# A change to a kernel

A Trainium2 kernel in raw Bass. Each change is traced through the code before it is run; then its result is given, and at the end why.

## The inputs

The reference program's inputs, by name, type and shape:

~~~text
x: float32 [4, 512, 128]
ctx_512: float32 [4, 77, 64]
g_xattn: float32 [4]
g_ffn: float32 [4]
L0_xattn_Wq: float32 [128, 128]
L0_xattn_bq: float32 [128]
L0_xattn_Wk: float32 [64, 128]
L0_xattn_bk: float32 [128]
L0_xattn_Wv: float32 [64, 128]
L0_xattn_bv: float32 [128]
L0_xattn_Wo: float32 [128, 128]
L0_xattn_bo: float32 [128]
L0_ffn_w1: float32 [512, 128]
L0_ffn_b1: float32 [512]
L0_ffn_w2: float32 [128, 512]
L0_ffn_b2: float32 [128]
L0_ffn_gamma: float32 [128]
L0_ffn_beta: float32 [128]
L1_xattn_ln1_g: float32 [128]
L1_xattn_ln1_b: float32 [128]
L1_xattn_ln2_g: float32 [128]
L1_xattn_ln2_b: float32 [128]
L1_xattn_a1_wq: float32 [16, 128, 32]
L1_xattn_a1_wk: float32 [16, 128, 32]
L1_xattn_a1_wv: float32 [16, 128, 32]
L1_xattn_a1_li1_w: float32 [512, 128]
L1_xattn_a1_li1_b: float32 [128]
L1_xattn_a1_lnx_g: float32 [128]
L1_xattn_a1_lnx_b: float32 [128]
L1_xattn_a1_lny_g: float32 [128]
L1_xattn_a1_lny_b: float32 [128]
L1_xattn_a1_ln3_g: float32 [128]
L1_xattn_a1_ln3_b: float32 [128]
L1_xattn_a1_li2_w: float32 [128, 512]
L1_xattn_a1_li2_b: float32 [512]
L1_xattn_a1_li3_w: float32 [512, 128]
L1_xattn_a1_li3_b: float32 [128]
L1_xattn_a2_wq: float32 [16, 128, 32]
L1_xattn_a2_wk: float32 [16, 64, 32]
L1_xattn_a2_wv: float32 [16, 64, 32]
L1_xattn_a2_li1_w: float32 [512, 128]
L1_xattn_a2_li1_b: float32 [128]
L1_xattn_a2_lnx_g: float32 [128]
L1_xattn_a2_lnx_b: float32 [128]
L1_xattn_a2_lny_g: float32 [64]
L1_xattn_a2_lny_b: float32 [64]
L1_xattn_a2_ln3_g: float32 [128]
L1_xattn_a2_ln3_b: float32 [128]
L1_xattn_a2_li2_w: float32 [128, 512]
L1_xattn_a2_li2_b: float32 [512]
L1_xattn_a2_li3_w: float32 [512, 128]
L1_xattn_a2_li3_b: float32 [128]
L1_ffn_Wq: float32 [16, 8, 128]
L1_ffn_bq: float32 [16, 8]
L1_ffn_Wk: float32 [16, 8, 128]
L1_ffn_bk: float32 [16, 8]
L1_ffn_Wv: float32 [16, 8, 128]
L1_ffn_bv: float32 [16, 8]
L1_ffn_We: float32 [8, 128, 128]
L1_ffn_be: float32 [8, 128]
L1_ffn_Wsw: float32 [8, 128]
L1_ffn_bsw: float32 [8]
L1_ffn_gamma: float32 [128]
L1_ffn_beta: float32 [128]
L2_xattn_Wq: float32 [128, 128]
L2_xattn_bq: float32 [128]
L2_xattn_Wk: float32 [64, 128]
L2_xattn_bk: float32 [128]
L2_xattn_Wv: float32 [64, 128]
L2_xattn_bv: float32 [128]
L2_ffn_rW1: float32 [128, 256]
L2_ffn_rb1: float32 [256]
L2_ffn_rW2: float32 [256, 4]
L2_ffn_rb2: float32 [4]
L2_ffn_We1: float32 [4, 128, 512]
L2_ffn_be1: float32 [4, 512]
L2_ffn_We2: float32 [4, 512, 128]
L2_ffn_be2: float32 [4, 128]
L3_xattn_Wq: float32 [128, 128]
L3_xattn_Wkv: float32 [256, 64]
L3_xattn_Wo: float32 [128, 128]
L3_ffn_Wqkv: float32 [384, 128]
L3_ffn_bqkv: float32 [384]
L3_ffn_Wo: float32 [128, 128]
L3_ffn_bo: float32 [128]
L3_ffn_g1: float32 [128]
L3_ffn_be1: float32 [128]
L3_ffn_g2: float32 [128]
L3_ffn_be2: float32 [128]
L3_ffn_Wg: float32 [8, 128]
L3_ffn_W1: float32 [8, 128, 512]
L3_ffn_b1: float32 [8, 512]
L3_ffn_W2: float32 [8, 512, 128]
L3_ffn_b2: float32 [8, 128]
~~~

## The kernel

This version passes the check below. Parts that the changes do not touch are left out, as marked.

~~~python
from contextlib import ExitStack
import concourse.bass as bass
import numpy as np
from concourse import mybir
F32 = mybir.dt.float32
BF16 = mybir.dt.bfloat16
ALU = mybir.AluOpType
ACT = mybir.ActivationFunctionType
AX = mybir.AxisListType
B, S, D = 4, 512, 128
C, KC = 64, 77
HEADS = 16
# ... lines 13 to 89 left out
def program(nc, xT, ctxT, const, packs, l2w, w1, w2, out, tables):
    ctx = ExitStack()
    with ctx:
# ... lines 93 to 96 left out
        ps = ctx.enter_context(nc.psum_tensor("ps", [128, 8, 512], F32))
# ... lines 98 to 100 left out
        def scb(i):
            return PSB[2 + i]
        def aux(u):
            return PSB[6 + u]
        ncst = sum(n for _, n in CONST)
# ... lines 106 to 112 left out
        for g, items in GROUPS.items():
            wt[g] = sb("w_" + g, [128, sum(c for _, _, c in items)])
# ... lines 115 to 119 left out
        identb = sb("identb", [128, 128], BF16)
        w1q = sb("w1q", [128, 512], BF16)
# ... lines 122 to 176 left out
        VECTOR = Steps(sem("vector_steps"), tables[2])
# ... lines 178 to 202 left out
        def rbank(x):
            return scb(x % 3)
# ... lines 205 to 344 left out
        def _(sp):
# ... lines 346 to 377 left out
                first_matrix(k)
            sp.wait_ge(answered, 16 * TILES)
            for n in range(B):
                sp.dma_start(big[:, n, :].rearrange("p (t d) -> p t d", t=4),
                             answers[512 * n:512 * n + 512, :].rearrange("(t p) d -> p t d", p=128))\
                    .then_inc(gathered[n], 16)
            for n in range(B):
                sp.wait_ge(*VECTOR["out", n])
                sp.dma_start(out[:, 512 * n:512 * n + 512], x_of(n)).then_inc(stored, 16)
            sp.wait_ge(stored, 16 * B)
        @block.gpsimd
        def _(pool):
            def turn(n):
                pool.wait_ge(turn_ended, 4 * n)
                pool.sem_inc(clearing, 1)
                for steps in ALL:
                    pool.sem_clear(steps.sem)
                pool.sem_clear(l2_loaded)
                pool.sem_inc(turn_begins, 1)
            def keep():
                for n in range(32):
                    j = ktile_of(n)
                    diag = prob(n)[:, :, 128 * j:128 * j + 128]
                    pool.wait_ge(*TENSOR["a1", "den", n])
                    pool.affine_select(diag, diag, pattern=[[0, 4], [-1, 128]], compare_op=ALU.is_gt, fill=0.0,
                                       base=0, channel_multiplier=1).then_inc(*POOL.did("a1", "mask", n))
            def columns_of_ones():
                pool.wait_ge(*TENSOR["a1", "AV", 31])
                for u in U:
                    own = vt[:] if u == 0 else vt1
                    for h in (0, 1):
                        ins = pool.tensor_copy(own[:, :, 256 * h:256 * h + 256],
                                               K["col8"][:, 256 - 256 * h:512 - 256 * h].unsqueeze(1).to_broadcast([128, 4, 256]))
                    ins.then_inc(*POOL.did("l1f", "ones", u))
            def keep_past():
                for n in range(32):
                    j = n % 4
                    diag = prob(n)[:, :, 128 * j:128 * j + 128]
                    pool.wait_ge(*SCALAR["l1f", "exp", n, 3])
                    pool.affine_select(diag, diag, pattern=[[0, 4], [1, 128]], compare_op=ALU.is_ge, fill=0.0,
                                       base=0, channel_multiplier=-1).then_inc(*POOL.did("l1f", "mask", n))
            def ones_beside(tag, free):
                for u in U:
                    if free:
                        pool.wait_ge(*TENSOR[free, u])
                    for h in (0, 1):
                        ins = pool.tensor_copy(vx[:, u, 256 * h:256 * h + 256], K["col8"][0:KC, 256 - 256 * h:512 - 256 * h])
                    ins.then_inc(*POOL.did(tag, "ones", u))
            turn(1)
            with pool.Fori(0, TURNS) as t:
                ones_beside("l0x", None)
                keep()
                columns_of_ones()
                keep_past()
                ones_beside("l3x", "l2x y")
                turn(t + 2)
                POOL.n = 0
            pool.memset(shares, 0.0).then_inc(*POOL.did("l3f zeros"))
            for i in range(B):
                pool.wait_ge(*VECTOR["l3f qkv", "q", i])
                pool.wait_ge(*VECTOR["l3f qkv", "k", 3])
                if i >= 2:
                    pool.wait_ge(*TENSOR["l3f S", i - 2])
                for j in (2, 3):
                    ins = pool.tensor_tensor(prods(i, j), qT[:, 0, i, :], keyed(j), ALU.mult)
                ins.then_inc(*POOL.did("l3f prod", i))
            pool.wait_ge(*TENSOR["l3f S", 3])
            for k in (3, 5, 15):
                ins = pool.memset(table(k), 0.0)
            ins.then_inc(*POOL.did("moe zeros"))
            pool.wait_ge(filled, 32)
            for i in range(16):
                pool.wait_ge(*VECTOR["moe where"])
                pool.wait_ge(*SCALAR["moe tokens", i // 4] if i < 15 else SCALAR["moe token tile"])
                pool.indirect_dma_start(by_expert, bass.IndirectOffsetOnAxis(ap=where[:, i:i + 1], axis=0), tokens(i),
                                        None).then_inc(scattered, 16)
            for k in range(TILES):
                pool.wait_ge(*VECTOR["moe answer", k])
                pool.indirect_dma_start(answers, bass.IndirectOffsetOnAxis(ap=token_of(k), axis=0), answer(k), None)\
                    .then_inc(answered, 16)
# ... lines 458 to 463 stand in the diff
                    pe.matmul(lin(u), K["centre"], src(u), start=True, stop=True).then_inc(*TENSOR.did(tag, "c", u))
# ... lines 465 to 470 stand in the diff
                    if h and h[0] == "R":
                        pe.wait_ge(*VECTOR[tag, "max", h[1], h[2]])
                    elif h and h[0] == "turned":
                        pe.wait_ge(*SCALAR[tag, "shift", h[1]])
                    elif h:
                        pe.wait_ge(*SCALAR[tag, "exp", h[1], h[2]])
                def rowscores(u, a):
                    i, hf = a // 2, a % 2
                    x = cplace("R", u, a)
                    free(x)
                    if a == 0:
                        pe.wait_ge(*VECTOR[tag, "kv", u])
                        pe.wait_ge(*VECTOR[tag, "q", u])
                    for b in (0, 1):
                        c = 2 * hf + b
                        at = slice(32 * c, 32 * c + 32)
                        if dh == 8:
                            mm = pe.matmul(PSB[cbank(x) + b][:, 0:4 * KC], qT[at, u, 0, 128 * i:128 * i + 128],
                                           kt[at, u].rearrange("p k t -> p (k t)"), start=True, stop=True,
                                           tile_position=(32 * c, 0))
                        else:
                            mm = pe.matmul(PSB[cbank(x) + b][:, 0:4 * KC], qT[:, u, c, 128 * i:128 * i + 128],
                                           apart(u)[:, c], start=True, stop=True)
                    mm.then_inc(*TENSOR.did(tag, "R", u, a))
                def turned(u):
                    x = cplace("turned", u)
                    pe.wait_ge(*VECTOR[tag, "cut", u])
                    free(x)
                    for i in range(4):
                        mm = pe.transpose(PSB[cbank(x)].bitcast(BF16)[:, 128 * i:128 * i + 128],
                                          cut[:, i].rearrange("p c r -> p (c r)"), identb[:])
                    mm.then_inc(*TENSOR.did(tag, "turned", u))
                def colscores(u, a):
                    k, hf = a // 2, a % 2
                    x = cplace("T", u, a)
                    free(x)
                    if a == 0:
                        pe.wait_ge(*SCALAR[tag, "shift", u])
                    for less in (False, True):
                        for b in (0, 1):
                            c = 2 * hf + b
                            at = slice(32 * c, 32 * c + 32)
                            keys = minus[at, k:k + 1].to_broadcast([32, KC]) if less else kt[at, u, k, :]
                            query = shift[at, u, :] if less else qT[at, u, 0 if dh == 8 else k, :]
                            mm = pe.matmul(PSB[cbank(x) + b][0:KC, :], keys, query, start=not less, stop=less,
                                           tile_position=(32 * c, 0))
                    mm.then_inc(*TENSOR.did(tag, "T", u, a))
                def sums(u, k):
                    if dh == 8:
                        return
                    pe.wait_ge(*SCALAR[tag, "exp", u, 2 * k + 1])
                    if u and k == 0:
                        pe.wait_ge(*SCALAR[tag, "den", 0])
                    for c in range(4):
                        mm = pe.matmul(PSB[1][32 * c:32 * c + 32, :],
                                       K["col8"][0:KC, 128 * k + 32 * c:128 * k + 32 * c + 32], cprob(u, k)[:, c, :],
                                       start=k == 0, stop=k == 3, tile_position=(0, 32 * c), skip_group_check=True)
                    mm.then_inc(*TENSOR.did(tag, "den", u, k))
                def values(u, k):
                    if dh == 8:
                        pe.wait_ge(*SCALAR[tag, "exp", u, 2 * k + 1])
                        if u and k % 2 == 0:
                            pe.wait_ge(*SCALAR[tag, "kept", 0, k // 2])
                    elif u or k:
                        pe.wait_ge(*SCALAR[tag, "o", u if k else 0, (k - 1) % 4])
                    for c in range(4):
                        at = 128 * k + 32 * c
                        mm = pe.matmul(PSB[k // 2 if dh == 8 else 0][32 * c:32 * c + 32, :], vx[:, u, at:at + 32],
                                       cprob(u, k)[:, c, :], start=dh == 32 or k % 2 == 0, stop=dh == 32 or k % 2 == 1,
                                       tile_position=(0, 32 * c), skip_group_check=True)
                    mm.then_inc(*TENSOR.did(tag, "AV", u, k))
                def heads(u, hf):
                    x = 34 + u
                    if hf == 0:
                        free_late(x)
                    pe.wait_ge(*SCALAR[tag, "kept", u, hf])
                    to = PSB[cbank(x)][:, 0:64].rearrange("p (i c k) -> p i c k", i=4, c=4)
                    source = (xn if hf == 0 else sq)[:, u, :]
                    for i in range(4):
                        mm = pe.matmul(to[:, i, :, 2 * hf:2 * hf + 2], source[:, 128 * i:128 * i + 128],
# ... lines 551 to 601 left out
            def attend():
# ... lines 603 to 616 left out
                def turned(Q):
# ... lines 618 to 620 left out
                    for i in range(4):
                        mm = pe.transpose(rbank(x).bitcast(BF16)[:, 128 * i:128 * i + 128],
                                          cut[:, i].rearrange("p c r -> p (c r)"), identb[:])
# ... lines 624 to 689 left out
            def attend_past(token_values, logits):
# ... lines 691 to 704 left out
                def diagonals(p, h):
                    x, lo = pplace(p, h), 128 * ktile_past(p)
                    for b in (0, 1):
                        mm = pe.matmul(PSB[pbank(x) + b][:, lo:lo + 128], identb[:], beyond[:], start=False, stop=True)
                    mm.then_inc(*TENSOR.did("l1f", "R", p, h))
                def turned(Q):
# ... lines 711 to 714 left out
                    for i in range(4):
                        mm = pe.transpose(PSB[pbank(x)].bitcast(BF16)[:, 128 * i:128 * i + 128],
                                          cut[:, i].rearrange("p c r -> p (c r)"), identb[:])
# ... lines 718 to 752 left out
                def heads(u, hf):
                    bank = 3 - 2 * u
                    pe.wait_ge(*(VECTOR["l1f", "raised", 7] if u == 0 else VECTOR["l1f", "later", 0]))
                    pe.wait_ge(*SCALAR["l1f", "kept", 2 * u + hf])
                    to = PSB[bank][:, 0:64].rearrange("p (i c k) -> p i c k", i=4, c=4)
# ... lines 758 to 761 left out
                def spread_out(tag, u, bank):
                    pe.wait_ge(*VECTOR["l1f", tag, u])
                    for i in range(4):
                        mm = pe.matmul(PSB[bank][:, 128 * i:128 * i + 128], xn[:, u, 128 * i:128 * i + 128], ident, start=True,
# ... lines 766 to 812 left out
            def chunks4(tag, w, src, ready, last_reader):
                for u in U:
                    for r in ready(u):
                        pe.wait_ge(*r)
                    for c in range(4):
                        if u:
                            pe.wait_ge(*last_reader(c))
                        pe.matmul(scb(c), w[:, 128 * c:128 * c + 128], src(u), start=True, stop=True)\
# ... lines 821 to 828 left out
            def context_kv(tag, wk, wv, src, dh):
                for u in U:
                    for g in range(4 if dh == 32 else 1):
                        pe.matmul(scb(2 * u)[:, KC * g:KC * g + KC], wk[:, 128 * g:128 * g + 128], src[:, u, :],
                                  start=True, stop=True)
                    nv = 512 if dh == 32 else 128
                    pe.matmul(scb(2 * u + 1)[0:KC, 0:nv], src[:, u, :], wv[:, 0:nv], start=True, stop=True)\
# ... lines 836 to 846 left out
            def experts(tag, E, W1, W2, src):
                def up(n):
                    e, u = n // 2, n % 2
                    for c in range(4):
                        if n:
                            pe.wait_ge(*SCALAR[tag + " act", (n - 1) // 2, (n - 1) % 2, c])
                        mm = pe.matmul(scb(c), W1(e)[:, 128 * c:128 * c + 128], src(u), start=True, stop=True)
# ... lines 854 to 888 left out
            with pe.Fori(0, TURNS) as t:
                pe.wait_ge(*VECTOR["begin", 1])
                context_kv("l0x", W["l0"]["Wk"], W["l0"]["Wv"], cs, 8)
                norm("l0x", lambda u: xs[:, u, :], lambda u: VECTOR["begin", u])
                linear("l0x q", W["l0"]["Wq"], lambda u: xn[:, u, :], lambda u: [VECTOR["l0x", "n", u]])
                cross("l0x", 8)
                linear("l0x y", W["l0"]["Wo"], lambda u: xn[:, u, :], lambda u: [VECTOR["l0x", "o", u]])
                for u in U:
                    pe.wait_ge(*VECTOR["l0x res", u])
# ... lines 898 to 900 left out
                for u in U:
                    pe.wait_ge(*VECTOR["l0f q1", u])
                    auxb = aux(u).bitcast(BF16)
                    for i in range(4):
                        mm = pe.transpose(auxb[:, 128 * i:128 * i + 128], tq(u)[:, 128 * i:128 * i + 128], identb[:])
                    mm.then_inc(*TENSOR.did("l0f q1T", u))
                for u in U:
                    pe.wait_ge(*VECTOR["l0f xq", u])
                    for i in range(4):
                        if u:
                            pe.wait_ge(*VECTOR["l0f h", 0, i])
                        pe.matmul(scb(i), xq(u)[:, 128 * i:128 * i + 128], w1q[:], start=True, stop=True)\
                            .then_inc(*TENSOR.did("l0f h", u, i))
                for u in U:
                    pe.wait_ge(*VECTOR["l0f q2", u])
                    for i in range(4):
                        if u:
                            pe.wait_ge(*SCALAR["l0f xq2", 0, i])
                        sbb = scb(i).bitcast(BF16)
                        for c in range(4):
                            mm = pe.transpose(sbb[:, 128 * c:128 * c + 128],
                                              tq2(u)[:, 512 * i + 128 * c:512 * i + 128 * c + 128], identb[:])
# ... lines 923 to 966 left out
                norm("l1c", lambda u: x1[:, u, :], lambda u: VECTOR["a1 x1", u])
                norm("l1d", lambda u: x1[:, u, :], lambda u: VECTOR["l1c x1", u])
# ... lines 969 to 999 left out
                def turned_hot(u):
                    pe.wait_ge(*VECTOR["l1f hot", u])
                    bank = (1, 2)[u]
                    if u:
                        pe.wait_ge(*VECTOR["l1f o", 1])
                    for i in range(4):
                        mm = pe.transpose(PSB[bank].bitcast(BF16)[0:E1, 128 * i:128 * i + 128], hot(u)[:, i, :], identb[:])
# ... lines 1007 to 1014 left out
                def chosen(n):
# ... lines 1016 to 1020 left out
                    pe.matmul(PSB[3 + n % 3], identb[0:E1, e:e + 1].to_broadcast([E1, 128]), hotT(u), start=True, stop=True)\
# ... lines 1022 to 1058 left out
                context_kv("l2x", w["Wk"], w["Wv"], cs, 8)
                norm("l2x", lambda u: xs[:, u, :], lambda u: VECTOR["l1f res", u])
                linear("l2x q", w["Wq"], lambda u: xn[:, u, :], lambda u: [VECTOR["l2x", "n", u]])
                for u in U:
                    pe.wait_ge(*VECTOR["l2x q", u])
                    pe.wait_ge(*VECTOR["l2x", "kv", 1])
                    for i in range(4):
                        mm = pe.matmul(scb(u)[:, KC * i:KC * i + KC], qT[:, u, 0, 128 * i:128 * i + 128],
                                       kt[:, u, 0, :], start=True, stop=True)
                    mm.then_inc(*TENSOR.did("l2x S", u))
                for u in U:
                    pe.wait_ge(*VECTOR["l2x nrm", u])
                    for i in range(4):
                        mm = pe.transpose(aux(u)[0:KC, 128 * i:128 * i + 128], pX(u)[:, 0, i, :], ident)
                    mm.then_inc(*TENSOR.did("l2x T", u))
                for u in U:
                    pe.wait_ge(*SCALAR["l2x ev", u])
                    pe.matmul(lin(u), vx[:, u, 0:128], sq[0:KC, u, :], start=True, stop=True)\
                        .then_inc(*TENSOR.did("l2x y", u))
                pe.transpose(scb(3)[0:E2, 0:128], w["be2"], ident).then_inc(*TENSOR.did("l2f b2"))
                norm("l2f", lambda u: xs[:, u, :], lambda u: VECTOR["l2x res", u])
                for u in U:
                    pe.wait_ge(*VECTOR["l2f", "n", u])
                    if u:
                        pe.wait_ge(*VECTOR["l2f b2"])
                    for c in range(2):
                        mm = pe.matmul(scb(2 * u + c), w["rW1"][:, 128 * c:128 * c + 128], xn[:, u, :], start=True,
                                       stop=True)
                    mm.then_inc(*TENSOR.did("l2f r", u))
                for u in U:
                    pe.wait_ge(*SCALAR["l2f r", u])
# ... lines 1090 to 1093 left out
                    mm.then_inc(*TENSOR.did("l2f logits", u))
                pe.wait_ge(l2_loaded, 16)
                def up(n):
                    e, u = n // 2, n % 2
                    for c in range(4):
                        if n:
                            pe.wait_ge(*SCALAR["l2f act", n - 1, c])
                        pe.matmul(scb(c), l2e[:, 512 * e + 128 * c:512 * e + 128 * c + 128], xn[:, u, :], start=True,
                                  stop=True).then_inc(*TENSOR.did("l2f up", n, c))
                def down(n):
                    e, u = n // 2, n % 2
                    pe.wait_ge(*SCALAR["l2f act", n, 3])
                    if e:
                        pe.wait_ge(*VECTOR["l2f out", n - 2])
# ... lines 1108 to 1112 left out
                    mm.then_inc(*TENSOR.did("l2f down", n))
                up(0)
                for n in range(2 * E2):
# ... lines 1116 to 1118 left out
                    if n == 2:
                        cw_turn("l2f", E2)
                for u in U:
                    pe.wait_ge(*VECTOR["l2f cwT", u])
                    pe.wait_ge(*VECTOR["l2f out", 2 * E2 - 2 + u])
# ... lines 1124 to 1128 left out
                    mm.then_inc(*TENSOR.did("l2f sum", u))
                w = W["l3"]
                pe.wait_ge(loaded["l3"], 16)
                context_kv("l3x", w["Wk"], w["Wv"], cs, 8)
                norm("l3x", lambda u: xs[:, u, :], lambda u: VECTOR["l2f res", u])
                linear("l3x q", w["Wq"], lambda u: xn[:, u, :], lambda u: [VECTOR["l3x", "n", u]])
                cross("l3x", 8)
                linear("l3x y", w["Wo"], lambda u: xn[:, u, :], lambda u: [VECTOR["l3x", "o", u]])
# ... lines 1137 to 1293 left out
        def _(act):
# ... lines 1295 to 1393 left out
            def mlp(tag, b2):
                gelu_set()
                for u in U:
                    for c in range(4):
                        act.wait_ge(*TENSOR[tag + " h", u, c])
                        A(hid[u][:, c, :], scb(c), ACT.Gelu, bias=b2[:, c:c + 1])\
                            .then_inc(*SCALAR.did(tag + " gelu", u, c))
                exp_set()
            def experts(tag, E, b1, func):
                for n in range(2 * E):
# ... lines 1404 to 1406 left out
                    for c in range(4):
                        act.wait_ge(*TENSOR[tag + " up", e, u, c])
                        A(hid[u][:, c, :], scb(c), func, bias=b1[:, 4 * e + c:4 * e + c + 1])\
# ... lines 1410 to 1432 left out
            with act.Fori(0, TURNS) as t:
                exp_set()
                norm("l0x")
                cross("l0x", 8)
# ... lines 1437 to 1443 left out
                for u in U:
                    for i in range(4):
                        act.wait_ge(*TENSOR["l0f q2T", u, i])
                        A(xq2(u)[:, :, 128 * i:128 * i + 128],
                          scb(i).bitcast(BF16)[:, 0:512].rearrange("p (c s) -> p c s", c=4), ACT.Identity)\
# ... lines 1449 to 1464 left out
                norm("l1c")
# ... lines 1466 to 1492 left out
                norm("l2x")
                for u in U:
                    act.wait_ge(*VECTOR["l2x sub", u])
                    A(pX(u)[:, 0], pX(u)[:, 0], ACT.Exp).then_inc(*SCALAR.did("l2x exp", u))
                for u in U:
                    act.wait_ge(*TENSOR["l2x T", u])
                    A(sq[0:KC, u, :], aux(u)[0:KC, :], ACT.Identity).then_inc(*SCALAR.did("l2x ev", u))
                act.wait_ge(loaded["l2"], 16)
                norm("l2f")
                gelu_set()
                for u in U:
                    act.wait_ge(*TENSOR["l2f r", u])
                    for c in range(2):
                        ins = A(hid[u][:, c, :], scb(2 * u + c), ACT.Gelu, bias=W["l2"]["rb1"][:, c:c + 1])
                    ins.then_inc(*SCALAR.did("l2f r", u))
                def hidden_values(n):
                    e, u = n // 2, n % 2
                    act.wait_ge(*TENSOR["l2f down", n - 2] if e else TENSOR["l2f logits", u])
                    for c in range(4):
                        act.wait_ge(*TENSOR["l2f up", n, c])
                        A(hid[u][:, c, :], scb(c), ACT.Gelu, bias=W["l2"]["be1"][:, 4 * e + c:4 * e + c + 1])\
                            .then_inc(*SCALAR.did("l2f act", n, c))
# ... lines 1515 to 1517 left out
                for u in U:
                    act.wait_ge(*VECTOR["l2f sub", u])
                    A(lg(u, E2), lg(u, E2), ACT.Exp).then_inc(*SCALAR.did("l2f e", u))
# ... lines 1521 to 1524 left out
                norm("l3x")
                cross("l3x", 8)
# ... lines 1527 to 1595 left out
        def _(v):
# ... lines 1597 to 1613 left out
            def context_kv(tag, bk, dh):
                for u in U:
                    v.wait_ge(*TENSOR[tag, "kv", u])
                    keys, vals = scb(2 * u), scb(2 * u + 1)
# ... lines 1618 to 1623 left out
                    elif tag == "l2x":
# ... lines 1625 to 1876 left out
            v.tensor_copy(identb[:], K["ident"])
# ... lines 1878 to 1884 left out
            for a, (w, wq) in enumerate(((W["l0"]["w1T"], w1q[:]), (W["l0"]["w2T"], w2q[:].rearrange("p c f -> p (c f)")))):
# ... lines 1886 to 1894 left out
            v.tensor_copy(beforeb[:], K["before"])
# ... lines 1896 to 1900 left out
            with v.Fori(0, TURNS) as t:
# ... lines 1902 to 1905 left out
                context_kv("l0x", W["l0"]["bk"], 8)
                norm("l0x", lambda u: xn[:, u, :])
                for u in U:
                    v.wait_ge(*TENSOR["l0x q", u])
                    v.tensor_scalar(qT[:, u, 0, :], lin(u), W["l0"]["bq"], 8 ** -0.5, ALU.add, ALU.mult)\
                        .then_inc(*VECTOR.did("l0x", "q", u))
                cross("l0x", 8, W["l0"]["bv"])
                v.wait_ge(gated, 1)
                for u in U:
                    v.wait_ge(*TENSOR["l0x y", u])
                    residual("l0x res", u, lin(u), 0, W["l0"]["bo"])
# ... lines 1917 to 1933 left out
                for u in U:
                    for i in range(4):
                        v.wait_ge(*TENSOR["l0f h", u, i])
                        v.scalar_tensor_tensor(hid[u][:, i, :], scb(i), sm(u, 50 + i, 1), W["l0"]["b1r"], ALU.mult,
# ... lines 1938 to 1982 left out
                norm("l1c", lambda u: x1[:, u, :])
                affine("l1c x1", lambda u: x1[:, u, :], lambda u: x1[:, u, :], w["ln2_g"], w["ln2_b"])
                norm("l1d", lambda u: xn[:, u, :])
                affine("a2 in", lambda u: xn[:, u, :], lambda u: xn[:, u, :], w["a2_lnx_g"], w["a2_lnx_b"])
                for u in U:
                    for c in range(4):
                        v.wait_ge(*TENSOR["a2 q", u, c])
                        v.tensor_scalar(qT[:, u, c, :], scb(c), 32 ** -0.5, None, ALU.mult)\
# ... lines 1991 to 2089 left out
                context_kv("l2x", w["bk"], 8)
                norm("l2x", lambda u: xn[:, u, :])
                for u in U:
                    v.wait_ge(*TENSOR["l2x q", u])
                    v.tensor_scalar(qT[:, u, 0, :], lin(u), w["bq"], None, ALU.add).then_inc(*VECTOR.did("l2x q", u))
                for u in U:
                    v.wait_ge(*TENSOR["l2x S", u])
                    softmax_sub(scb(u)[:, 0:4 * KC].rearrange("p (j k) -> p j k", j=4), pX(u)[:, 0], sm(u, 0, 4), 2)\
                        .then_inc(*VECTOR.did("l2x sub", u))
                for u in U:
                    v.wait_ge(*SCALAR["l2x exp", u])
# ... lines 2101 to 2103 left out
                    v.tensor_tensor(pX(u)[:, 0], pX(u)[:, 0], bc(s, KC), ALU.mult).then_inc(*VECTOR.did("l2x nrm", u))
                for u in U:
                    v.wait_ge(*TENSOR["l2x y", u])
                    residual("l2x res", u, lin(u), 2, w["bv"])
                v.wait_ge(*TENSOR["l2f b2"])
                v.tensor_copy(part[0:E2, 0, 0:128], scb(3)[0:E2, 0:128]).then_inc(*VECTOR.did("l2f b2"))
                norm("l2f", lambda u: xn[:, u, :])
                for u in U:
                    v.wait_ge(*TENSOR["l2f logits", u])
# ... lines 2113 to 2120 left out
                    v.tensor_tensor(hv, hv, h2, ALU.add).then_inc(*VECTOR.did("l2f sub", u))
                for u in U:
                    v.wait_ge(*SCALAR["l2f e", u])
# ... lines 2124 to 2127 left out
                    v.tensor_tensor(view(u, 64, E2), lgv, hv, ALU.mult).then_inc(*VECTOR.did("l2f cw", u))
                v.wait_ge(*VECTOR.last())
                def weighed(n):
                    e, u = n // 2, n % 2
                    v.wait_ge(*TENSOR["l2f down", n])
                    if e:
                        v.wait_ge(*VECTOR["l2f out", n - 2])
# ... lines 2135 to 2138 left out
                    last.then_inc(*VECTOR.did("l2f out", n))
                for n in range(2 * E2):
                    weighed(n)
                    if n == 2:
                        cw_turned("l2f", E2)
                for u in U:
                    v.wait_ge(*TENSOR["l2f sum", u])
                    residual("l2f res", u, aux(u), 6)
                context_kv("l3x", 0.0, 8)
                norm("l3x", lambda u: xn[:, u, :])
                for u in U:
                    v.wait_ge(*TENSOR["l3x q", u])
                    v.tensor_scalar(qT[:, u, 0, :], lin(u), 8 ** -0.5, None, ALU.mult)\
                        .then_inc(*VECTOR.did("l3x", "q", u))
                cross("l3x", 8)
                for u in U:
                    v.wait_ge(*TENSOR["l3x y", u])
                    residual("l3x res", u, lin(u), 3)
# ... lines 2157 to 2317 left out
def declare(nc):
    def arg(name, shape):
        return nc.dram_tensor(name, shape, F32, kind="ExternalInput").ap()
    packs = {g: arg("in_" + g, (128, sum(c for _, _, c in items))) for g, items in GROUPS.items()}
    return (arg("in_x", (128, B * S)), arg("in_ctx", (C, B * KC)), arg("in_const", (128, sum(n for _, n in CONST))),
            packs, arg("in_l2w", (128, 2 * E2 * 512)), arg("in_w1", (128, E3, 512)), arg("in_w2", (128, E3, 512)),
            nc.dram_tensor("out_0", (128, B * S), F32, kind="ExternalOutput").ap())
def layout(i):
# ... lines 2326 to 2376 left out
    out["in_const"] = np.concatenate([table[k] for k, _ in CONST], axis=1)
    return {k: np.ascontiguousarray(v) for k, v in out.items()}
def kernel(**inputs):
# ... lines 2380 to 2382 left out
    trial, nc = (bacc.Bacc("TRN2", target_bir_lowering=False, num_devices=1) for _ in range(2))
# ... lines 2384 to 2386 left out
~~~

## The check

Each version is built for the chip and then run in the instruction-level simulator with its race detector on. The run must end, and the outputs must be finite and agree with the reference within bounds. A version can fail by a data race, a semaphore race, a deadlock, NaN or inf, wrong values, a read of memory that it has not written, or a refusal by the build. The simulator fills memory that was never written with NaN and refuses most reads of bytes that still belong to an earlier tile.

## Change 1, to the kernel above

~~~diff
--- before.py
+++ after.py
@@ -458,6 +458,9 @@
         @block.tensor
         def _(pe):
             ident = K["ident"]
+            def busy(bank, n):
+                for _ in range(n):
+                    pe.matmul(bank, identb[:], w1q[:], start=True, stop=True)
             def norm(tag, src, ready, dim=128):
                 for u in U:
                     pe.wait_ge(*ready(u))
@@ -465,6 +468,8 @@
                 for u in U:
                     pe.wait_ge(*SCALAR[tag, "sq", u])
                     pe.matmul(aux(u), K["mean"], sq[:, u, :], start=True, stop=True).then_inc(*TENSOR.did(tag, "v", u))
+                if tag not in ("l0x", "l1c", "l2x", "l3x"):
+                    busy(scb(3), 6)
             def cross(tag, dh):
                 def free(x):
                     h = cbefore(x)
~~~

### Trace

1. The diff, hunk by hunk.
   - Hunk 1 adds `busy(bank, n)` on the tensor queue: `n` matmuls of `identb[:]` [128,128] BF16 with `w1q[:]` [128,512] BF16 into `bank`, all `start=True, stop=True`, with no wait and no increment.
   - Hunk 2 adds `busy(scb(3), 6)` at the end of `norm`, unless the tag is l0x, l1c, l2x or l3x. `scb(3)` is `PSB[5]`. The printed calls that reach it are `norm("l1d", ...)` and `norm("l2f", ...)`; others may stand in left-out lines.

2. Is the operand form legal? The contraction is over 128 partitions, both operands are BF16 in SBUF, and the output is [128,512] fp32, which is 2 KiB or exactly one bank. The passing code already has `pe.matmul(scb(i), xq(u)[...], w1q[:], ...)` with the same moving operand, and `identb[:]` as a stationary operand in `diagonals`. By the TensorE limits, a 512-column output fits. No refusal follows.

3. Are `identb` and `w1q` written first? The vector queue fills both before its `Fori`. In the loop the tensor queue waits `VECTOR["begin", 1]` before any norm, and l2f comes much later. No printed line rewrites either tensor in the loop. This closes, and the data are finite.

4. Do the counts shift? `busy` increments nothing, so every `TENSOR.did` value keeps its number. The six matmuls wait on nothing, so no new cycle can arise.

5. Who else holds bank 5 around l1d? After l1c and l1d, `a2 q` writes `scb(c)`, c=0..3, and the vector queue reads each after `TENSOR["a2 q", u, c]`. The `busy` group precedes those matmuls on the tensor queue. The earlier user of bank 5 is in left-out lines; l1d starts only after `VECTOR["l1c x1", u]`, which follows the whole of the l1c norm. Nothing printed is open here.

6. Who holds bank 5 around l2f? The tensor queue runs `pe.transpose(scb(3)[0:E2, 0:128], w["be2"], ident).then_inc(*TENSOR.did("l2f b2"))`, and then `norm("l2f", ...)`. The reader is on the vector queue: `v.wait_ge(*TENSOR["l2f b2"])`, `v.tensor_copy(part[0:E2, 0, 0:128], scb(3)[0:E2, 0:128]).then_inc(*VECTOR.did("l2f b2"))`. So bank 5 holds a live value when norm begins.

7. Before the change, the next write of bank 5 was `scb(2 * u + c)` at u=1, c=1, after `pe.wait_ge(*VECTOR["l2f b2"])`. At u=0 the banks are `scb(0)` and `scb(1)`. The six new matmuls now come before that wait, inside norm.

8. Does a wait within norm order the copy first? The tensor queue passes:
   - u=0 and u=1: `ready(u)` = `VECTOR["l2x res", u]`, then the `c` matmul into `lin(u)`;
   - u=0 and u=1: `SCALAR["l2f", "sq", u]`, then the `v` matmul into `aux(u)`.

   On the vector queue `l2x res` 1 comes before the copy, so its increment says nothing of the copy. The waits on `VECTOR["l2f", "n", u]` that come after the copy stand outside norm, behind `busy`.

9. Could `SCALAR["l2f", "sq", u]` carry the order? It would have to wait on the copy itself or on a vector step later than the copy. The scalar `norm` body is left out. Printed around it are `act.wait_ge(loaded["l2"], 16)` and `norm("l2f")`, with no vector wait. The name and the tensor lines give a chain from `c` to a square to `v`, and the vector's own norm follows the copy. On the printed lines no edge runs from copy to `busy`.

10. What does the overlap do? The first `busy` matmul overwrites partitions 0 to 127, columns 0 to 511 of bank 5, including [0:E2, 0:128]. If the copy is still running, it is a tensor write against a vector read of the same bank and quadrant, which the Trainium skill's PSUM page calls a collision that the hardware does not arbitrate. If `busy` wins outright, `part` receives rows of `w1q` instead of the bias. The copy is likely early, since the chain through `sq` takes several instructions, so the values could come out right by timing; the race detector still sees two unordered accesses.

11. Later uses at l2f: the `scb(3)` matmul at u=1 starts with `start=True` after `busy` on the same queue, so it overwrites cleanly.

12. The fault met first is the unordered pair at l2f: the `busy` write of bank 5 against the `tensor_copy` of `scb(3)[0:E2, 0:128]`. Wrong values are possible if the copy loses that race or is still running when `busy` writes. The forecast is a data race; what remains uncertain is the unseen scalar norm.

Verdict before the run: it fails with a data race (chance of passing: 12 in 100).

### Result

The version failed with a data race.

~~~text
PsumBankConflict: PSUM bank conflict (core 0): PE WRITE(ps) and the earlier DVE READ(ps) both use PSUM bank 5, partitions 0-31, and nothing orders them: the earlier instruction is DVE instruction #673 and engine PE is only synchronized with DVE instructions through #672.
Prior Instruction I-8521 : DVE TensorCopy wait:S[tensor_steps]>=881 out=[dt.float32@part_set:[[1024, 4], [1, 128]]] in=[dt.float32@ps_set+2560:[[4096, 4], [1, 128]]]  update:S[vector_steps]++1
Current Instruction I-3827 :  PE Matmult out=[dt.float32@ps_set+2560:[[4096, 128], [1, 512]]] in=[dt.bfloat16@w1q_set:[[512, 128], [1, 512]], dt.bfloat16@identb_set:[[128, 128], [1, 128]]] start_tensor_calc=True stop_tensor_calc=True tile_size=(128, 128) tile_position=(0, 0) 
~~~

## Trying a fix

Step 12 of the trace names this fault, and steps 6 to 9 set it out. The DVE read is `tensor_copy` #673 of `scb(3)[0:E2, 0:128]`, bank 5; the PE write is the first `busy` matmul, while PE is synchronized only through DVE #672. The wait on `VECTOR["l2f b2"]` must stand before `busy`.

~~~diff
--- before.py
+++ after.py
@@ -469,4 +469,6 @@
                     pe.wait_ge(*SCALAR[tag, "sq", u])
                     pe.matmul(aux(u), K["mean"], sq[:, u, :], start=True, stop=True).then_inc(*TENSOR.did(tag, "v", u))
+                if tag == "l2f":
+                    pe.wait_ge(*VECTOR["l2f b2"])
                 if tag not in ("l0x", "l1c", "l2x", "l3x"):
                     busy(scb(3), 6)
~~~

The wait counts the increment of the copy itself, so all six matmuls follow the read of bank 5. The copy needs only `TENSOR["l2f b2"]` and earlier vector work, all issued before the wait, so no cycle forms, and no count shifts. The remaining risk is a later `norm` call in left-out lines, likely in the last layer, where bank 5 may still have a reader. The calls before l2f in the first turn raised no conflict. Chance of passing: 82 in 100.

The patched version passed the check.

The run confirms that the added wait orders the l2f pair and that no later conflict appears in the simulator; the patched version was not run on a chip. It cures the fault and keeps all six matmuls at l2f. Given up is only their freedom to start before the copy: the next matmuls wait on `VECTOR["l2f", "n", u]`, which follows it anyway. The doubt about later norms rested on left-out lines; the printed lines show no other place to mend.

## Why change 1 failed

The deciding rule is that a tensor write to a PSUM bank and quadrant must be ordered against every read or write there by another engine, here the earlier read by the vector engine; it comes from the PSUM page and the message. Before the change the wait on `VECTOR["l2f b2"]` under `if u:` protected these lines, since the tensor queue wrote no printed matmul into bank 5 ahead of it.

A chip would be exposed too: the PSUM page says a tensor write and a vector read on one bank and quadrant at once raise `PSUM_COLLISION`, with no arbitration, and readers mostly get wrong data. Whether the two overlap there is a matter of timing (not run).

The trace in hindsight. The forecast before the change's run was right. Steps 6 to 9 decided it, and they hold.

Step 9 rested on the left-out scalar `norm` body; the message settles that no order reached the tensor engine through it. Step 5 left the earlier user of bank 5 at l1d open in left-out lines. The patched version keeps `busy` for "l1d" without a new wait and passed, which settles that doubt for the simulator only. Step 10's case in which `part` receives rows of `w1q` was not seen in a run; in the patched version the wait rules it out.

To carry over. When filler matmuls are put into a helper with several callers, check at each call which other engine may still read or write the target bank in the quadrants that the filler writes, and whether a wait that covers that access stands before the filler or only after the helper returns.
